# A change to a kernel

A Trainium2 kernel in raw Bass. Each change is traced through the code before it is run; then its result is given, and at the end why.

## The inputs

From the reference program:

~~~python
kernel_name = 'mk_rec_standalone_d1_rec_r8_ae1365'
_drawn_inputs = setup_inputs
def setup_inputs(seed: int=0):
    np.random.seed(seed)
    _w = jnp.asarray
    def _rec_inputs():
        import jax
        import jax.numpy as jnp
        _rk = jax.random.key(seed)
        r_interactions = jnp.stack([jax.random.randint(jax.random.fold_in(jax.random.fold_in(_rk, 1), 0), (2048,), 1, 9997, jnp.int32), jax.random.randint(jax.random.fold_in(jax.random.fold_in(_rk, 1), 1), (2048,), 7, 1250, jnp.int32)], axis=1)
        return r_interactions
    r_interactions = _rec_inputs()
    def _L0_rec_setup():
        import jax, jax.numpy as jnp
        import numpy as np
        NUM_USERS = 12500
        NUM_ITEMS = 1250
        USER_DIM = 32
        ITEM_DIM = 32
        H1 = 128
        H2 = 128
        BATCH = 512
        key = jax.random.key(seed)
        ks = jax.random.split(key, 10)
        interactions = jax.random.randint(ks[0], (BATCH, 2), 0, NUM_ITEMS, dtype=jnp.int64)
        users_emb_w = jax.random.normal(ks[1], (NUM_USERS, USER_DIM), dtype=jnp.float32)
        items_emb_w = jax.random.normal(ks[2], (NUM_ITEMS, ITEM_DIM), dtype=jnp.float32)
        d_in = USER_DIM + ITEM_DIM
        w1 = jax.random.normal(ks[3], (H1, d_in), dtype=jnp.float32) / np.sqrt(d_in)
        b1 = jnp.zeros((H1,), dtype=jnp.float32)
        w2 = jax.random.normal(ks[4], (H2, H1), dtype=jnp.float32) / np.sqrt(H1)
        b2 = jnp.zeros((H2,), dtype=jnp.float32)
        head_in = NUM_ITEMS + H2
        w_head = jax.random.normal(ks[5], (NUM_ITEMS, head_in), dtype=jnp.float32) / np.sqrt(head_in)
        b_head = jnp.zeros((NUM_ITEMS,), dtype=jnp.float32)
        return {'interactions': interactions, 'users_emb_w': users_emb_w, 'items_emb_w': items_emb_w, 'w1': w1, 'b1': b1, 'w2': w2, 'b2': b2, 'w_head': w_head, 'b_head': b_head}
    _L0_rec_all = _L0_rec_setup()
    _L0_rec_in = {k: v for k, v in _L0_rec_all.items() if k in ('users_emb_w', 'items_emb_w', 'w1', 'b1', 'w2', 'b2', 'w_head', 'b_head')}
    del _L0_rec_all
    return {'r_interactions': r_interactions, 'L0_rec_users_emb_w': _L0_rec_in['users_emb_w'], 'L0_rec_items_emb_w': _L0_rec_in['items_emb_w'], 'L0_rec_w1': _L0_rec_in['w1'], 'L0_rec_b1': _L0_rec_in['b1'], 'L0_rec_w2': _L0_rec_in['w2'], 'L0_rec_b2': _L0_rec_in['b2'], 'L0_rec_w_head': _L0_rec_in['w_head'], 'L0_rec_b_head': _L0_rec_in['b_head']}
def setup_inputs(seed=0):
    import zlib
    import numpy as np
    out = dict(_drawn_inputs(seed))
    spreads = {'L0_rec_b1': (0.0, 0.8), 'L0_rec_b2': (0.0, 0.762), 'L0_rec_b_head': (0.0, 0.1)}
    factors = {}
    for name, (base, spread) in spreads.items():
        noise = np.random.default_rng([zlib.crc32(name.encode()), seed]).standard_normal(out[name].shape)
        drawn = base * np.exp(spread * noise) if base else spread * noise
        out[name] = jnp.asarray(drawn.astype(out[name].dtype))
    for name, factor in factors.items():
        out[name] = (out[name] * factor).astype(out[name].dtype)
    return out
~~~

## The kernel

This version passes the check below.

~~~python
from contextlib import ExitStack
import concourse.bass as bass
from concourse import mybir
P = 128
BANK = 512
J = 2
IN_FLIGHT = 4
ALU = mybir.AluOpType
ACT = mybir.ActivationFunctionType
F32 = mybir.dt.float32
F32R = mybir.dt.float32r
I32 = mybir.dt.int32
def rec_head_kernel(nc, pairs, user_rows, item_rows, w1T, b1, w2T, b2, w_hiddenT, b_head, out):
    B = pairs.shape[0]
    UD = user_rows.shape[1]
    K1, H1 = w1T.shape
    H2, N = w_hiddenT.shape
    ID = K1 - UD
    ITEM_ROW = ID + N
    ROW = UD + ITEM_ROW
    TILES = B // P
    GROUPS = TILES // J
    GP = J * P
    chunks = [(c, min(BANK, N - c)) for c in range(0, N, BANK)]
    BANKS = len(chunks)
    assert B % (P * J) == 0 and H1 == P and H2 == P and 2 * K1 == P and item_rows.shape[1] == ITEM_ROW
    assert GROUPS % 2 == 0 and GROUPS >= 6 and IN_FLIGHT == 2 * J
    pairs_v = pairs.rearrange("(p t) c -> p (t c)", p=P)
    out_v = out.rearrange("(p t) n -> p (t n)", p=P)
    with ExitStack() as ctx:
        def sb(name, shape, dt):
            return ctx.enter_context(nc.sbuf_tensor(name, shape, dt))
        def psum(name, shape, dt):
            return ctx.enter_context(nc.psum_tensor(name, shape, dt))
        def sem(name):
            return ctx.enter_context(nc.semaphore(name))
        rows = sb("rows", [P, TILES * ROW], F32)
        idx = sb("idx", [P, TILES * 2], I32)
        ident = sb("ident", [P, P], F32)
        w1T_f = sb("w1T_f", [2 * K1, H1], F32)
        w1T_hi = sb("w1T_hi", [2 * K1, H1], F32R)
        w1T_lo = sb("w1T_lo", [2 * K1, H1], F32R)
        w2T_sb = sb("w2T_sb", [H1, H2], F32)
        b1_sb = sb("b1_sb", [H1, 1], F32)
        b2_sb = sb("b2_sb", [H2, 1], F32)
        w_hid_f = sb("w_hid_f", [H2, N], F32)
        w_hid_hi = sb("w_hid_hi", [H2, N], F32R)
        w_hid_lo = sb("w_hid_lo", [H2, N], F32R)
        bias_f = sb("bias_f", [2, N], F32)
        bias_hi = sb("bias_hi", [2, N], F32R)
        bias_parts = sb("bias_parts", [P, N], F32R)
        bias_sel = sb("bias_sel", [P, P], F32R)
        bias_all = sb("bias_all", [P, N], F32)
        ones = sb("ones", [1, P], F32)
        minus_on_lo = sb("minus_on_lo", [2, 1], F32)
        warm = sb("warm", [P, 1], F32)
        emb = sb("emb", [P, J * 2 * K1], F32)
        embT = sb("embT", [2 * K1, GP], F32R)
        h1T = sb("h1T", [H1, GP], F32)
        h2T_f = sb("h2T_f", [H2, GP], F32)
        h2T_hi = sb("h2T_hi", [H2, GP], F32R)
        h2T_lo = sb("h2T_lo", [H2, GP], F32R)
        acc = [psum(f"acc{s}", [P, BANKS * BANK], F32) for s in range(J)]
        ps_in = psum("ps_in", [P, BANK], F32)
        ps_l2 = psum("ps_l2", [P, BANK], F32)
        s_idx = sem("s_idx")
        s_w1 = sem("s_w1")
        s_w2 = sem("s_w2")
        s_b12 = sem("s_b12")
        s_hidden = sem("s_hidden")
        s_bhead = sem("s_bhead")
        s_rows = [sem(f"s_rows{i}") for i in range(IN_FLIGHT)]
        s_zero = sem("s_zero")
        s_ident = sem("s_ident")
        s_const = sem("s_const")
        s_w1_parts = sem("s_w1_parts")
        s_hid_hi = sem("s_hid_hi")
        s_hid_lo = sem("s_hid_lo")
        s_bias_parts = sem("s_bias_parts")
        s_bias_spread = sem("s_bias_spread")
        s_bias_all = sem("s_bias_all")
        s_biased = sem("s_biased")
        s_emb_hi = sem("s_emb_hi")
        s_emb = sem("s_emb")
        s_xT = sem("s_xT")
        s_embT = sem("s_embT")
        s_l1 = sem("s_l1")
        s_h1 = sem("s_h1")
        s_l2 = sem("s_l2")
        s_h2 = sem("s_h2")
        s_h2_lo = sem("s_h2_lo")
        s_acc_free = sem("s_acc_free")
        s_acc = sem("s_acc")
        s_prob = sem("s_prob")
        s_out = sem("s_out")
        s_last_acc = sem("s_last_acc")
        s_last_sum = sem("s_last_sum")
        s_last_prob = sem("s_last_prob")
        def logits(t):
            return rows[:, bass.ds(t * ROW + K1, N)]
        def last_logits(c, n):
            at = (TILES - 1) * ROW + K1 + c
            return rows[:, at:at + n]
        block = ctx.enter_context(nc.Block())
        @block.sync
        def _(sp):
            sp.dma_start(idx[:], pairs_v).then_inc(s_idx, 16)
            sp.dma_start(bias_f[:], b_head.rearrange("(a n) -> a n", a=1).to_broadcast((2, N))).then_inc(s_bhead, 16)
            sp.dma_start(w1T_f[0:K1, :], w1T).then_inc(s_w1, 16)
            sp.dma_start(w2T_sb[:], w2T).then_inc(s_w2, 16)
            with sp.Fori(0, TILES - 1) as t:
                sp.wait_ge(s_prob, t + 1)
                sp.dma_start(out_v[:, bass.ds(t * N, N)], logits(t)).then_inc(s_out, 16)
            for i, (c, n) in enumerate(chunks):
                sp.wait_ge(s_last_prob, i + 1)
                at = (TILES - 1) * N + c
                sp.dma_start(out_v[:, at:at + n], last_logits(c, n)).then_inc(s_out, 16)
            sp.wait_ge(s_out, 16 * (TILES - 1 + BANKS))
        @block.gpsimd
        def _(pool):
            nc.gpsimd.memset(ident[:], 0.0).then_inc(s_zero, 1)
            pool.wait_ge(s_zero, 1)
            nc.gpsimd.affine_select(out=ident[:], in_=ident[:], compare_op=ALU.not_equal, fill=1.0, base=0,
                                    pattern=[[-1, P]], channel_multiplier=1).then_inc(s_ident, 1)
            pool.wait_ge(s_idx, 16)
            for t in range(TILES):
                landed = s_rows[t % IN_FLIGHT]
                if t >= IN_FLIGHT:
                    pool.wait_ge(landed, 32 * (t // IN_FLIGHT))
                at = t * ROW
                nc.gpsimd.indirect_dma_start(
                    out=rows[:, at + UD:at + ROW], out_offset=None, in_=item_rows,
                    in_offset=bass.IndirectOffsetOnAxis(ap=idx[:, 2 * t + 1:2 * t + 2], axis=0),
                ).then_inc(landed, 16)
                nc.gpsimd.indirect_dma_start(
                    out=rows[:, at:at + UD], out_offset=None, in_=user_rows,
                    in_offset=bass.IndirectOffsetOnAxis(ap=idx[:, 2 * t:2 * t + 1], axis=0),
                ).then_inc(landed, 16)
        @block.vector
        def _(dve):
            nc.vector.memset(ones[:], 1.0).then_inc(s_const, 1)
            nc.vector.memset(warm[:], 0.0).then_inc(s_const, 1)
            nc.vector.memset(minus_on_lo[:], -1.0).then_inc(s_const, 1)
            nc.vector.memset(bias_sel[:].bitcast(F32), 0.0).then_inc(s_const, 1)
            nc.vector.memset(bias_parts[:].bitcast(F32), 0.0).then_inc(s_acc_free, 1)
            dve.wait_ge(s_const, 4)
            nc.vector.memset(minus_on_lo[0:1, :], 0.0).then_inc(s_const, 1)
            nc.vector.memset(bias_sel[0:2, :].bitcast(F32), 1.0).then_inc(s_const, 1)
            dve.wait_ge(s_w1, 32)
            nc.vector.tensor_copy(w1T_hi[:], w1T_f[:]).then_inc(s_w1_parts, 1)
            dve.wait_ge(s_w1_parts, 1)
            nc.vector.tensor_tensor(w1T_lo[:], w1T_f[:], w1T_hi[:].bitcast(F32), ALU.subtract).then_inc(s_w1_parts, 1)
            dve.wait_ge(s_bhead, 16)
            dve.wait_ge(s_const, 6)
            dve.wait_ge(s_acc_free, 1)
            nc.vector.tensor_copy(bias_hi[:], bias_f[:]).then_inc(s_bias_parts, 1)
            dve.wait_ge(s_bias_parts, 1)
            nc.vector.scalar_tensor_tensor(
                out=bias_parts[0:2, :], in0=bias_hi[:].bitcast(F32), scalar=minus_on_lo[:], in1=bias_f[:],
                op0=ALU.mult, op1=ALU.add).then_inc(s_bias_parts, 1)
            dve.wait_ge(s_hid_hi, 1)
            nc.vector.tensor_tensor(w_hid_lo[:], w_hid_f[:], w_hid_hi[:].bitcast(F32),
                                    ALU.subtract).then_inc(s_hid_lo, 1)
            def split_embeddings(g, first, nth):
                for j in range(J):
                    dve.wait_ge(s_rows[first + j], nth * 32)
                tiles = rows[:, bass.ds(g * J * ROW, J * ROW)].rearrange("p (j r) -> p j r", j=J)[:, :, 0:K1]
                parts = emb[:].rearrange("p (j s k) -> p j s k", j=J, s=2)
                nc.vector.tensor_copy(parts[:, :, 0, :].bitcast(F32R), tiles).then_inc(s_emb_hi, 1)
                dve.wait_ge(s_emb_hi, g + 1)
                nc.vector.tensor_tensor(parts[:, :, 1, :], tiles, parts[:, :, 0, :], ALU.subtract).then_inc(s_emb, 1)
            def copy_embT(g):
                dve.wait_ge(s_xT, g + 1)
                nc.vector.tensor_copy(embT[:], ps_in[:, 0:GP]).then_inc(s_embT, 1)
            def split_h2(g, j):
                dve.wait_ge(s_h2, g * J + j + 1)
                at = slice(j * P, (j + 1) * P)
                nc.vector.tensor_tensor(h2T_lo[:, at], h2T_f[:, at], h2T_hi[:, at].bitcast(F32),
                                        ALU.subtract).then_inc(s_h2_lo, 1)
            def add_rows(g, j):
                t = g * J + j
                dve.wait_ge(s_acc, t + 1)
                nc.vector.tensor_tensor(logits(t), acc[j][:, 0:N], logits(t), ALU.add).then_inc(s_acc_free, 1)
            def add_bias(t):
                nc.vector.tensor_tensor(logits(t), logits(t), bias_all[:], ALU.add).then_inc(s_biased, 1)
            def step(g, first, nth):
                split_embeddings(g + 2, first, nth)
                add_rows(g, 0)
                split_h2(g + 1, 0)
                copy_embT(g + 2)
                add_rows(g, 1)
                split_h2(g + 1, 1)
            split_embeddings(0, 0, 1)
            copy_embT(0)
            dve.wait_ge(s_bias_all, 1)
            add_bias(0)
            split_embeddings(1, J, 1)
            split_h2(0, 0)
            split_h2(0, 1)
            copy_embT(1)
            add_bias(1)
            dve.wait_ge(s_biased, 1)
            add_rows(0, 0)
            split_embeddings(2, 0, 2)
            split_h2(1, 0)
            copy_embT(2)
            dve.wait_ge(s_biased, 2)
            add_rows(0, 1)
            split_h2(1, 1)
            with dve.Fori(0, (GROUPS - 4) // 2) as i:
                step(2 * i + 1, J, i + 2)
                step(2 * i + 2, 0, i + 3)
            step(GROUPS - 3, J, TILES // IN_FLIGHT)
            add_rows(GROUPS - 2, 0)
            split_h2(GROUPS - 1, 0)
            add_bias(TILES - 1)
            add_rows(GROUPS - 2, 1)
            split_h2(GROUPS - 1, 1)
            add_rows(GROUPS - 1, 0)
            dve.wait_ge(s_biased, J + 1)
            for i, (c, n) in enumerate(chunks):
                dve.wait_ge(s_last_acc, i + 1)
                nc.vector.tensor_tensor(last_logits(c, n), acc[J - 1][:, c:c + n], last_logits(c, n),
                                        ALU.add).then_inc(s_last_sum, 1)
        @block.scalar
        def _(act):
            act.dma_start(w_hid_f[:], w_hiddenT).then_inc(s_hidden, 16)
            act.dma_start(w1T_f[K1:2 * K1, :], w1T).then_inc(s_w1, 16)
            act.dma_start(b1_sb[:], b1.rearrange("(p a) -> p a", a=1)).then_inc(s_b12, 16)
            act.dma_start(b2_sb[:], b2.rearrange("(p a) -> p a", a=1)).then_inc(s_b12, 16)
            act.wait_ge(s_const, 2)
            nc.scalar.activation(warm[:], warm[:], ACT.Sigmoid)
            act.wait_ge(s_hidden, 16)
            nc.scalar.activation(w_hid_hi[:], w_hid_f[:], ACT.Copy).then_inc(s_hid_hi, 1)
            act.wait_ge(s_bias_spread, 1)
            nc.scalar.activation(bias_all[:], acc[1][:, 0:N], ACT.Copy).then_inc(s_bias_all, 1)
            def relu_1(g):
                act.wait_ge(s_l1, g + 1)
                nc.scalar.activation(h1T[:], ps_in[:, 0:GP], ACT.Relu, bias=b1_sb[:]).then_inc(s_h1, 1)
            def relu_2(j):
                at = slice(j * P, (j + 1) * P)
                nc.scalar.activation(h2T_hi[:, at], ps_l2[:, at], ACT.Relu, bias=b2_sb[:])
                nc.scalar.activation(h2T_f[:, at], ps_l2[:, at], ACT.Relu, bias=b2_sb[:]).then_inc(s_h2, 1)
            def sigmoid(g, j):
                t = g * J + j
                act.wait_ge(s_acc_free, t + 1 + J)
                nc.scalar.activation(logits(t), logits(t), ACT.Sigmoid).then_inc(s_prob, 1)
            def step(g, with_l1):
                act.wait_ge(s_l2, g + 2)
                act.wait_ge(s_acc, g * J + 1)
                relu_2(0)
                sigmoid(g, 0)
                act.wait_ge(s_acc, g * J + 2)
                relu_2(1)
                if with_l1:
                    relu_1(g + 2)
                sigmoid(g, 1)
            act.wait_ge(s_b12, 32)
            relu_1(0)
            act.wait_ge(s_bias_all, 1)
            act.sem_inc(s_acc_free, 1)
            act.wait_ge(s_l2, 1)
            relu_2(0)
            relu_2(1)
            relu_1(1)
            sigmoid(0, 0)
            act.wait_ge(s_l2, 2)
            act.wait_ge(s_acc, J)
            relu_2(0)
            relu_2(1)
            relu_1(2)
            sigmoid(0, 1)
            with act.Fori(1, GROUPS - 2) as g:
                step(g, True)
            step(GROUPS - 2, False)
            sigmoid(GROUPS - 1, 0)
            for i, (c, n) in enumerate(chunks):
                act.wait_ge(s_last_sum, i + 1)
                nc.scalar.activation(last_logits(c, n), last_logits(c, n), ACT.Sigmoid).then_inc(s_last_prob, 1)
        @block.tensor
        def _(pe):
            def transpose(g):
                pe.wait_ge(s_emb, g + 1)
                for j in range(J):
                    last = nc.tensor.transpose(ps_in[:, j * P:(j + 1) * P], emb[:, j * P:(j + 1) * P], ident[:])
                last.then_inc(s_xT, 1)
            def layer_1(g):
                pe.wait_ge(s_embT, g + 1)
                nc.tensor.matmul(ps_in[:, 0:GP], w1T_hi[:], embT[:], start=True, stop=False)
                nc.tensor.matmul(ps_in[:, 0:GP], w1T_lo[:], embT[:], start=False, stop=True).then_inc(s_l1, 1)
            def layer_2(g):
                pe.wait_ge(s_h1, g + 1)
                nc.tensor.matmul(ps_l2[:, 0:GP], w2T_sb[:], h1T[:], start=True, stop=True).then_inc(s_l2, 1)
            def products(j):
                at = slice(j * P, (j + 1) * P)
                return [(h2T_hi[:, at], w_hid_hi), (h2T_hi[:, at], w_hid_lo), (h2T_lo[:, at], w_hid_hi)]
            def head(g, j, with_bias):
                t = g * J + j
                pe.wait_ge(s_acc_free, t + 1)
                pe.wait_ge(s_h2_lo, t + 1)
                terms = products(j) + ([(bias_sel[:], bias_parts)] if with_bias else [])
                for k, (h, w) in enumerate(terms):
                    for c, n in chunks:
                        last = nc.tensor.matmul(acc[j][:, c:c + n], h, w[:, c:c + n],
                                                start=(k == 0), stop=(k == len(terms) - 1))
                last.then_inc(s_acc, 1)
            def last_head():
                pe.wait_ge(s_acc_free, TILES)
                pe.wait_ge(s_h2_lo, TILES)
                terms = products(J - 1)
                for c, n in chunks:
                    for k, (h, w) in enumerate(terms):
                        last = nc.tensor.matmul(acc[J - 1][:, c:c + n], h, w[:, c:c + n],
                                                start=(k == 0), stop=(k == len(terms) - 1))
                    last.then_inc(s_last_acc, 1)
            def step(g, with_bias, with_l1):
                head(g, 0, with_bias)
                layer_2(g + 1)
                if with_l1:
                    transpose(g + 2)
                head(g, 1, with_bias)
                if with_l1:
                    layer_1(g + 2)
            pe.wait_ge(s_const, 1)
            pe.wait_ge(s_bhead, 16)
            for c, n in chunks:
                last = nc.tensor.matmul(acc[1][:, c:c + n], ones[:], bias_f[0:1, c:c + n], start=True, stop=True)
            last.then_inc(s_bias_spread, 1)
            pe.wait_ge(s_ident, 1)
            transpose(0)
            pe.wait_ge(s_w1_parts, 2)
            layer_1(0)
            pe.wait_ge(s_w2, 16)
            layer_2(0)
            transpose(1)
            pe.wait_ge(s_hid_lo, 1)
            pe.wait_ge(s_bias_parts, 2)
            head(0, 0, False)
            layer_1(1)
            head(0, 1, False)
            layer_2(1)
            transpose(2)
            layer_1(2)
            with pe.Fori(1, GROUPS - 2) as g:
                step(g, True, True)
            step(GROUPS - 2, True, False)
            head(GROUPS - 1, 0, True)
            last_head()
def kernel(r_interactions, L0_rec_users_emb_w, L0_rec_items_emb_w, L0_rec_w1, L0_rec_b1, L0_rec_w2, L0_rec_b2,
           L0_rec_w_head, L0_rec_b_head):
    import numpy as np
    import concourse.bacc as bacc
    from concourse.bass_utils import run_bass_kernel_spmd
    n_items = L0_rec_w_head.shape[0]
    head = np.asarray(L0_rec_w_head)
    arrays = {
        "pairs": np.asarray(r_interactions),
        "user_rows": np.asarray(L0_rec_users_emb_w),
        "item_rows": np.concatenate([np.asarray(L0_rec_items_emb_w), head[:, :n_items].T], axis=1),
        "w1T": np.asarray(L0_rec_w1).T,
        "b1": np.asarray(L0_rec_b1),
        "w2T": np.asarray(L0_rec_w2).T,
        "b2": np.asarray(L0_rec_b2),
        "w_hiddenT": head[:, n_items:].T,
        "b_head": np.asarray(L0_rec_b_head),
    }
    arrays = {name: np.ascontiguousarray(a) for name, a in arrays.items()}
    nc = bacc.Bacc("TRN2", target_bir_lowering=False, num_devices=1)
    args = [nc.dram_tensor(name, a.shape, mybir.dt.from_np(a.dtype), kind="ExternalInput").ap()
            for name, a in arrays.items()]
    args.append(nc.dram_tensor("probs", (r_interactions.shape[0], n_items), F32, kind="ExternalOutput").ap())
    rec_head_kernel(nc, *args)
    r = run_bass_kernel_spmd(nc, [arrays], core_ids=[0])
    return r.results[0]["probs"]
~~~

## The check

Each version is built for the chip and then run in the instruction-level simulator with its race detector on. The run must end, and the outputs must be finite and agree with the reference within bounds. A version can fail by a data race, a semaphore race, a deadlock, NaN or inf, wrong values, a read of memory that it has not written, or a refusal by the build. The simulator fills memory that was never written with NaN and refuses most reads of bytes that still belong to an earlier tile.

## Change 1, to the kernel above

~~~diff
--- before.py
+++ after.py
@@ -3,7 +3,7 @@
 from concourse import mybir
 P = 128
 BANK = 512
-J = 2
+SLOTS = 2
 IN_FLIGHT = 4
 ALU = mybir.AluOpType
 ACT = mybir.ActivationFunctionType
@@ -19,14 +19,16 @@
     ITEM_ROW = ID + N
     ROW = UD + ITEM_ROW
     TILES = B // P
-    GROUPS = TILES // J
-    GP = J * P
+    LAST = TILES - 1
+    BP = 125
+    BC = N // BP
     chunks = [(c, min(BANK, N - c)) for c in range(0, N, BANK)]
     BANKS = len(chunks)
-    assert B % (P * J) == 0 and H1 == P and H2 == P and 2 * K1 == P and item_rows.shape[1] == ITEM_ROW
-    assert GROUPS % 2 == 0 and GROUPS >= 6 and IN_FLIGHT == 2 * J
+    assert B % P == 0 and H1 == P and H2 == P and K1 <= P and item_rows.shape[1] == ITEM_ROW
+    assert BP * BC == N and TILES > IN_FLIGHT
     pairs_v = pairs.rearrange("(p t) c -> p (t c)", p=P)
     out_v = out.rearrange("(p t) n -> p (t n)", p=P)
+    bias_v = b_head.rearrange("(p c) -> p c", p=BP)
     with ExitStack() as ctx:
         def sb(name, shape, dt):
             return ctx.enter_context(nc.sbuf_tensor(name, shape, dt))
@@ -37,85 +39,79 @@
         rows = sb("rows", [P, TILES * ROW], F32)
         idx = sb("idx", [P, TILES * 2], I32)
         ident = sb("ident", [P, P], F32)
-        w1T_f = sb("w1T_f", [2 * K1, H1], F32)
-        w1T_hi = sb("w1T_hi", [2 * K1, H1], F32R)
-        w1T_lo = sb("w1T_lo", [2 * K1, H1], F32R)
+        w1T_sb = sb("w1T_sb", [K1, H1], F32)
         w2T_sb = sb("w2T_sb", [H1, H2], F32)
         b1_sb = sb("b1_sb", [H1, 1], F32)
         b2_sb = sb("b2_sb", [H2, 1], F32)
         w_hid_f = sb("w_hid_f", [H2, N], F32)
         w_hid_hi = sb("w_hid_hi", [H2, N], F32R)
         w_hid_lo = sb("w_hid_lo", [H2, N], F32R)
-        bias_f = sb("bias_f", [2, N], F32)
-        bias_hi = sb("bias_hi", [2, N], F32R)
+        bias_f = sb("bias_f", [BP, BC], F32)
+        bias_hi = sb("bias_hi", [BP, BC], F32R)
+        bias_lo = sb("bias_lo", [BP, BC], F32R)
         bias_parts = sb("bias_parts", [P, N], F32R)
         bias_sel = sb("bias_sel", [P, P], F32R)
-        bias_all = sb("bias_all", [P, N], F32)
-        ones = sb("ones", [1, P], F32)
-        minus_on_lo = sb("minus_on_lo", [2, 1], F32)
         warm = sb("warm", [P, 1], F32)
-        emb = sb("emb", [P, J * 2 * K1], F32)
-        embT = sb("embT", [2 * K1, GP], F32R)
-        h1T = sb("h1T", [H1, GP], F32)
-        h2T_f = sb("h2T_f", [H2, GP], F32)
-        h2T_hi = sb("h2T_hi", [H2, GP], F32R)
-        h2T_lo = sb("h2T_lo", [H2, GP], F32R)
-        acc = [psum(f"acc{s}", [P, BANKS * BANK], F32) for s in range(J)]
-        ps_in = psum("ps_in", [P, BANK], F32)
-        ps_l2 = psum("ps_l2", [P, BANK], F32)
+        embT = sb("embT", [K1, P], F32)
+        h1T = sb("h1T", [H1, P], F32)
+        h2T_f = sb("h2T_f", [H2, P], F32)
+        h2T_hi = [sb(f"h2T_hi{s}", [H2, P], F32R) for s in range(SLOTS)]
+        h2T_lo = [sb(f"h2T_lo{s}", [H2, P], F32R) for s in range(SLOTS)]
+        acc = [psum(f"acc{s}", [P, BANKS * BANK], F32) for s in range(SLOTS)]
+        ps_x = psum("ps_x", [P, BANK], F32)
+        ps_h = psum("ps_h", [P, BANK], F32)
         s_idx = sem("s_idx")
         s_w1 = sem("s_w1")
         s_w2 = sem("s_w2")
         s_b12 = sem("s_b12")
         s_hidden = sem("s_hidden")
         s_bhead = sem("s_bhead")
-        s_rows = [sem(f"s_rows{i}") for i in range(IN_FLIGHT)]
+        s_rows = [sem(f"s_rows{t}") for t in range(TILES)]
         s_zero = sem("s_zero")
         s_ident = sem("s_ident")
         s_const = sem("s_const")
-        s_w1_parts = sem("s_w1_parts")
         s_hid_hi = sem("s_hid_hi")
         s_hid_lo = sem("s_hid_lo")
-        s_bias_parts = sem("s_bias_parts")
-        s_bias_spread = sem("s_bias_spread")
-        s_bias_all = sem("s_bias_all")
-        s_biased = sem("s_biased")
-        s_emb_hi = sem("s_emb_hi")
-        s_emb = sem("s_emb")
+        s_bias_split = sem("s_bias_split")
+        s_bias_row = sem("s_bias_row")
         s_xT = sem("s_xT")
         s_embT = sem("s_embT")
         s_l1 = sem("s_l1")
         s_h1 = sem("s_h1")
         s_l2 = sem("s_l2")
+        s_h2_hi = sem("s_h2_hi")
         s_h2 = sem("s_h2")
         s_h2_lo = sem("s_h2_lo")
-        s_acc_free = sem("s_acc_free")
         s_acc = sem("s_acc")
+        s_sum = sem("s_sum")
         s_prob = sem("s_prob")
         s_out = sem("s_out")
         s_last_acc = sem("s_last_acc")
         s_last_sum = sem("s_last_sum")
         s_last_prob = sem("s_last_prob")
-        def logits(t):
-            return rows[:, bass.ds(t * ROW + K1, N)]
-        def last_logits(c, n):
-            at = (TILES - 1) * ROW + K1 + c
-            return rows[:, at:at + n]
+        def embedding(t):
+            return rows[:, t * ROW:t * ROW + K1]
+        def logits(t, c=0, n=N):
+            return rows[:, t * ROW + K1 + c:t * ROW + K1 + c + n]
         block = ctx.enter_context(nc.Block())
         @block.sync
         def _(sp):
             sp.dma_start(idx[:], pairs_v).then_inc(s_idx, 16)
-            sp.dma_start(bias_f[:], b_head.rearrange("(a n) -> a n", a=1).to_broadcast((2, N))).then_inc(s_bhead, 16)
-            sp.dma_start(w1T_f[0:K1, :], w1T).then_inc(s_w1, 16)
+            sp.dma_start(bias_f[:], bias_v).then_inc(s_bhead, 16)
+            sp.dma_start(w1T_sb[:], w1T).then_inc(s_w1, 16)
             sp.dma_start(w2T_sb[:], w2T).then_inc(s_w2, 16)
-            with sp.Fori(0, TILES - 1) as t:
+            sp.wait_ge(s_const, 3)
+            sp.wait_ge(s_bias_split, 2)
+            for r, part in enumerate((bias_hi, bias_lo)):
+                sp.dma_start(bias_parts[r:r + 1, :].bitcast(F32).rearrange("a (p c) -> a p c", p=BP),
+                             part[:].bitcast(F32)).then_inc(s_bias_row, 16)
+            for t in range(LAST):
                 sp.wait_ge(s_prob, t + 1)
-                sp.dma_start(out_v[:, bass.ds(t * N, N)], logits(t)).then_inc(s_out, 16)
+                sp.dma_start(out_v[:, t * N:(t + 1) * N], logits(t)).then_inc(s_out, 16)
             for i, (c, n) in enumerate(chunks):
                 sp.wait_ge(s_last_prob, i + 1)
-                at = (TILES - 1) * N + c
-                sp.dma_start(out_v[:, at:at + n], last_logits(c, n)).then_inc(s_out, 16)
-            sp.wait_ge(s_out, 16 * (TILES - 1 + BANKS))
+                sp.dma_start(out_v[:, LAST * N + c:LAST * N + c + n], logits(LAST, c, n)).then_inc(s_out, 16)
+            sp.wait_ge(s_out, 16 * (LAST + BANKS))
         @block.gpsimd
         def _(pool):
             nc.gpsimd.memset(ident[:], 0.0).then_inc(s_zero, 1)
@@ -124,228 +120,146 @@
                                     pattern=[[-1, P]], channel_multiplier=1).then_inc(s_ident, 1)
             pool.wait_ge(s_idx, 16)
             for t in range(TILES):
-                landed = s_rows[t % IN_FLIGHT]
                 if t >= IN_FLIGHT:
-                    pool.wait_ge(landed, 32 * (t // IN_FLIGHT))
+                    pool.wait_ge(s_rows[t - IN_FLIGHT], 32)
                 at = t * ROW
                 nc.gpsimd.indirect_dma_start(
                     out=rows[:, at + UD:at + ROW], out_offset=None, in_=item_rows,
                     in_offset=bass.IndirectOffsetOnAxis(ap=idx[:, 2 * t + 1:2 * t + 2], axis=0),
-                ).then_inc(landed, 16)
+                ).then_inc(s_rows[t], 16)
                 nc.gpsimd.indirect_dma_start(
                     out=rows[:, at:at + UD], out_offset=None, in_=user_rows,
                     in_offset=bass.IndirectOffsetOnAxis(ap=idx[:, 2 * t:2 * t + 1], axis=0),
-                ).then_inc(landed, 16)
+                ).then_inc(s_rows[t], 16)
         @block.vector
         def _(dve):
-            nc.vector.memset(ones[:], 1.0).then_inc(s_const, 1)
             nc.vector.memset(warm[:], 0.0).then_inc(s_const, 1)
-            nc.vector.memset(minus_on_lo[:], -1.0).then_inc(s_const, 1)
             nc.vector.memset(bias_sel[:].bitcast(F32), 0.0).then_inc(s_const, 1)
-            nc.vector.memset(bias_parts[:].bitcast(F32), 0.0).then_inc(s_acc_free, 1)
-            dve.wait_ge(s_const, 4)
-            nc.vector.memset(minus_on_lo[0:1, :], 0.0).then_inc(s_const, 1)
+            nc.vector.memset(bias_parts[:].bitcast(F32), 0.0).then_inc(s_const, 1)
+            dve.wait_ge(s_const, 3)
             nc.vector.memset(bias_sel[0:2, :].bitcast(F32), 1.0).then_inc(s_const, 1)
-            dve.wait_ge(s_w1, 32)
-            nc.vector.tensor_copy(w1T_hi[:], w1T_f[:]).then_inc(s_w1_parts, 1)
-            dve.wait_ge(s_w1_parts, 1)
-            nc.vector.tensor_tensor(w1T_lo[:], w1T_f[:], w1T_hi[:].bitcast(F32), ALU.subtract).then_inc(s_w1_parts, 1)
             dve.wait_ge(s_bhead, 16)
-            dve.wait_ge(s_const, 6)
-            dve.wait_ge(s_acc_free, 1)
-            nc.vector.tensor_copy(bias_hi[:], bias_f[:]).then_inc(s_bias_parts, 1)
-            dve.wait_ge(s_bias_parts, 1)
-            nc.vector.scalar_tensor_tensor(
-                out=bias_parts[0:2, :], in0=bias_hi[:].bitcast(F32), scalar=minus_on_lo[:], in1=bias_f[:],
-                op0=ALU.mult, op1=ALU.add).then_inc(s_bias_parts, 1)
+            nc.vector.tensor_copy(bias_hi[:], bias_f[:]).then_inc(s_bias_split, 1)
+            dve.wait_ge(s_bias_split, 1)
+            nc.vector.tensor_tensor(bias_lo[:], bias_f[:], bias_hi[:].bitcast(F32),
+                                    ALU.subtract).then_inc(s_bias_split, 1)
             dve.wait_ge(s_hid_hi, 1)
             nc.vector.tensor_tensor(w_hid_lo[:], w_hid_f[:], w_hid_hi[:].bitcast(F32),
                                     ALU.subtract).then_inc(s_hid_lo, 1)
-            def split_embeddings(g, first, nth):
-                for j in range(J):
-                    dve.wait_ge(s_rows[first + j], nth * 32)
-                tiles = rows[:, bass.ds(g * J * ROW, J * ROW)].rearrange("p (j r) -> p j r", j=J)[:, :, 0:K1]
-                parts = emb[:].rearrange("p (j s k) -> p j s k", j=J, s=2)
-                nc.vector.tensor_copy(parts[:, :, 0, :].bitcast(F32R), tiles).then_inc(s_emb_hi, 1)
-                dve.wait_ge(s_emb_hi, g + 1)
-                nc.vector.tensor_tensor(parts[:, :, 1, :], tiles, parts[:, :, 0, :], ALU.subtract).then_inc(s_emb, 1)
-            def copy_embT(g):
-                dve.wait_ge(s_xT, g + 1)
-                nc.vector.tensor_copy(embT[:], ps_in[:, 0:GP]).then_inc(s_embT, 1)
-            def split_h2(g, j):
-                dve.wait_ge(s_h2, g * J + j + 1)
-                at = slice(j * P, (j + 1) * P)
-                nc.vector.tensor_tensor(h2T_lo[:, at], h2T_f[:, at], h2T_hi[:, at].bitcast(F32),
+            def copy_embT(t):
+                dve.wait_ge(s_xT, t + 1)
+                nc.vector.tensor_copy(embT[:], ps_x[0:K1, 0:P]).then_inc(s_embT, 1)
+            def split_h2(t):
+                dve.wait_ge(s_h2, t + 1)
+                nc.vector.tensor_tensor(h2T_lo[t % SLOTS][:], h2T_f[:], h2T_hi[t % SLOTS][:].bitcast(F32),
                                         ALU.subtract).then_inc(s_h2_lo, 1)
-            def add_rows(g, j):
-                t = g * J + j
+            def add_rows(t):
                 dve.wait_ge(s_acc, t + 1)
-                nc.vector.tensor_tensor(logits(t), acc[j][:, 0:N], logits(t), ALU.add).then_inc(s_acc_free, 1)
-            def add_bias(t):
-                nc.vector.tensor_tensor(logits(t), logits(t), bias_all[:], ALU.add).then_inc(s_biased, 1)
-            def step(g, first, nth):
-                split_embeddings(g + 2, first, nth)
-                add_rows(g, 0)
-                split_h2(g + 1, 0)
-                copy_embT(g + 2)
-                add_rows(g, 1)
-                split_h2(g + 1, 1)
-            split_embeddings(0, 0, 1)
+                nc.vector.tensor_tensor(logits(t), acc[t % SLOTS][:, 0:N], logits(t), ALU.add).then_inc(s_sum, 1)
             copy_embT(0)
-            dve.wait_ge(s_bias_all, 1)
-            add_bias(0)
-            split_embeddings(1, J, 1)
-            split_h2(0, 0)
-            split_h2(0, 1)
             copy_embT(1)
-            add_bias(1)
-            dve.wait_ge(s_biased, 1)
-            add_rows(0, 0)
-            split_embeddings(2, 0, 2)
-            split_h2(1, 0)
-            copy_embT(2)
-            dve.wait_ge(s_biased, 2)
-            add_rows(0, 1)
-            split_h2(1, 1)
-            with dve.Fori(0, (GROUPS - 4) // 2) as i:
-                step(2 * i + 1, J, i + 2)
-                step(2 * i + 2, 0, i + 3)
-            step(GROUPS - 3, J, TILES // IN_FLIGHT)
-            add_rows(GROUPS - 2, 0)
-            split_h2(GROUPS - 1, 0)
-            add_bias(TILES - 1)
-            add_rows(GROUPS - 2, 1)
-            split_h2(GROUPS - 1, 1)
-            add_rows(GROUPS - 1, 0)
-            dve.wait_ge(s_biased, J + 1)
+            split_h2(0)
+            for t in range(TILES):
+                if t >= 1:
+                    add_rows(t - 1)
+                if t + 1 < TILES:
+                    split_h2(t + 1)
+                if t + 2 < TILES:
+                    copy_embT(t + 2)
             for i, (c, n) in enumerate(chunks):
                 dve.wait_ge(s_last_acc, i + 1)
-                nc.vector.tensor_tensor(last_logits(c, n), acc[J - 1][:, c:c + n], last_logits(c, n),
+                nc.vector.tensor_tensor(logits(LAST, c, n), acc[LAST % SLOTS][:, c:c + n], logits(LAST, c, n),
                                         ALU.add).then_inc(s_last_sum, 1)
         @block.scalar
         def _(act):
             act.dma_start(w_hid_f[:], w_hiddenT).then_inc(s_hidden, 16)
-            act.dma_start(w1T_f[K1:2 * K1, :], w1T).then_inc(s_w1, 16)
             act.dma_start(b1_sb[:], b1.rearrange("(p a) -> p a", a=1)).then_inc(s_b12, 16)
             act.dma_start(b2_sb[:], b2.rearrange("(p a) -> p a", a=1)).then_inc(s_b12, 16)
-            act.wait_ge(s_const, 2)
+            act.wait_ge(s_const, 1)
             nc.scalar.activation(warm[:], warm[:], ACT.Sigmoid)
             act.wait_ge(s_hidden, 16)
             nc.scalar.activation(w_hid_hi[:], w_hid_f[:], ACT.Copy).then_inc(s_hid_hi, 1)
-            act.wait_ge(s_bias_spread, 1)
-            nc.scalar.activation(bias_all[:], acc[1][:, 0:N], ACT.Copy).then_inc(s_bias_all, 1)
-            def relu_1(g):
-                act.wait_ge(s_l1, g + 1)
-                nc.scalar.activation(h1T[:], ps_in[:, 0:GP], ACT.Relu, bias=b1_sb[:]).then_inc(s_h1, 1)
-            def relu_2(j):
-                at = slice(j * P, (j + 1) * P)
-                nc.scalar.activation(h2T_hi[:, at], ps_l2[:, at], ACT.Relu, bias=b2_sb[:])
-                nc.scalar.activation(h2T_f[:, at], ps_l2[:, at], ACT.Relu, bias=b2_sb[:]).then_inc(s_h2, 1)
-            def sigmoid(g, j):
-                t = g * J + j
-                act.wait_ge(s_acc_free, t + 1 + J)
+            def relu_1(t):
+                act.wait_ge(s_l1, t + 1)
+                nc.scalar.activation(h1T[:], ps_h[:, 0:P], ACT.Relu, bias=b1_sb[:]).then_inc(s_h1, 1)
+            def relu_2(t):
+                act.wait_ge(s_l2, t + 1)
+                nc.scalar.activation(h2T_hi[t % SLOTS][:], ps_h[:, P:2 * P], ACT.Relu,
+                                     bias=b2_sb[:]).then_inc(s_h2_hi, 1)
+                nc.scalar.activation(h2T_f[:], ps_h[:, P:2 * P], ACT.Relu, bias=b2_sb[:]).then_inc(s_h2, 1)
+            def sigmoid(t):
+                act.wait_ge(s_sum, t + 1)
                 nc.scalar.activation(logits(t), logits(t), ACT.Sigmoid).then_inc(s_prob, 1)
-            def step(g, with_l1):
-                act.wait_ge(s_l2, g + 2)
-                act.wait_ge(s_acc, g * J + 1)
-                relu_2(0)
-                sigmoid(g, 0)
-                act.wait_ge(s_acc, g * J + 2)
-                relu_2(1)
-                if with_l1:
-                    relu_1(g + 2)
-                sigmoid(g, 1)
             act.wait_ge(s_b12, 32)
             relu_1(0)
-            act.wait_ge(s_bias_all, 1)
-            act.sem_inc(s_acc_free, 1)
-            act.wait_ge(s_l2, 1)
             relu_2(0)
-            relu_2(1)
-            relu_1(1)
-            sigmoid(0, 0)
-            act.wait_ge(s_l2, 2)
-            act.wait_ge(s_acc, J)
-            relu_2(0)
-            relu_2(1)
-            relu_1(2)
-            sigmoid(0, 1)
-            with act.Fori(1, GROUPS - 2) as g:
-                step(g, True)
-            step(GROUPS - 2, False)
-            sigmoid(GROUPS - 1, 0)
+            for t in range(TILES):
+                if t + 1 < TILES:
+                    relu_1(t + 1)
+                    relu_2(t + 1)
+                if t >= 1:
+                    sigmoid(t - 1)
             for i, (c, n) in enumerate(chunks):
                 act.wait_ge(s_last_sum, i + 1)
-                nc.scalar.activation(last_logits(c, n), last_logits(c, n), ACT.Sigmoid).then_inc(s_last_prob, 1)
+                nc.scalar.activation(logits(LAST, c, n), logits(LAST, c, n), ACT.Sigmoid).then_inc(s_last_prob, 1)
         @block.tensor
         def _(pe):
-            def transpose(g):
-                pe.wait_ge(s_emb, g + 1)
-                for j in range(J):
-                    last = nc.tensor.transpose(ps_in[:, j * P:(j + 1) * P], emb[:, j * P:(j + 1) * P], ident[:])
-                last.then_inc(s_xT, 1)
-            def layer_1(g):
-                pe.wait_ge(s_embT, g + 1)
-                nc.tensor.matmul(ps_in[:, 0:GP], w1T_hi[:], embT[:], start=True, stop=False)
-                nc.tensor.matmul(ps_in[:, 0:GP], w1T_lo[:], embT[:], start=False, stop=True).then_inc(s_l1, 1)
-            def layer_2(g):
-                pe.wait_ge(s_h1, g + 1)
-                nc.tensor.matmul(ps_l2[:, 0:GP], w2T_sb[:], h1T[:], start=True, stop=True).then_inc(s_l2, 1)
-            def products(j):
-                at = slice(j * P, (j + 1) * P)
-                return [(h2T_hi[:, at], w_hid_hi), (h2T_hi[:, at], w_hid_lo), (h2T_lo[:, at], w_hid_hi)]
-            def head(g, j, with_bias):
-                t = g * J + j
-                pe.wait_ge(s_acc_free, t + 1)
+            def transpose(t):
+                pe.wait_ge(s_rows[t], 32)
+                nc.tensor.transpose(ps_x[0:K1, 0:P], embedding(t), ident[:]).then_inc(s_xT, 1)
+            def layer_1(t):
+                pe.wait_ge(s_embT, t + 1)
+                if t >= 1:
+                    pe.wait_ge(s_h2, t)
+                nc.tensor.matmul(ps_h[:, 0:P], w1T_sb[:], embT[:], start=True, stop=True).then_inc(s_l1, 1)
+            def layer_2(t):
+                pe.wait_ge(s_h1, t + 1)
+                nc.tensor.matmul(ps_h[:, P:2 * P], w2T_sb[:], h1T[:], start=True, stop=True).then_inc(s_l2, 1)
+            def one_pass(t, h, w, first, end):
+                for c, n in chunks:
+                    last = nc.tensor.matmul(acc[t % SLOTS][:, c:c + n], h, w[:, c:c + n], start=first, stop=end)
+                return last
+            def head(t):
+                s = t % SLOTS
+                if t >= SLOTS:
+                    pe.wait_ge(s_sum, t - SLOTS + 1)
+                one_pass(t, bias_sel[:], bias_parts, True, False)
+                if t + 1 < TILES:
+                    layer_2(t + 1)
+                pe.wait_ge(s_h2_hi, t + 1)
+                one_pass(t, h2T_hi[s][:], w_hid_hi, False, False)
+                if t + 2 < TILES:
+                    transpose(t + 2)
+                one_pass(t, h2T_hi[s][:], w_hid_lo, False, False)
                 pe.wait_ge(s_h2_lo, t + 1)
-                terms = products(j) + ([(bias_sel[:], bias_parts)] if with_bias else [])
-                for k, (h, w) in enumerate(terms):
-                    for c, n in chunks:
-                        last = nc.tensor.matmul(acc[j][:, c:c + n], h, w[:, c:c + n],
-                                                start=(k == 0), stop=(k == len(terms) - 1))
-                last.then_inc(s_acc, 1)
-            def last_head():
-                pe.wait_ge(s_acc_free, TILES)
-                pe.wait_ge(s_h2_lo, TILES)
-                terms = products(J - 1)
+                one_pass(t, h2T_lo[s][:], w_hid_hi, False, True).then_inc(s_acc, 1)
+                if t + 2 < TILES:
+                    layer_1(t + 2)
+            def last_head(t):
+                s = t % SLOTS
+                pe.wait_ge(s_sum, t - SLOTS + 1)
+                pe.wait_ge(s_h2_hi, t + 1)
+                pe.wait_ge(s_h2_lo, t + 1)
+                terms = [(bias_sel, bias_parts), (h2T_hi[s], w_hid_hi), (h2T_hi[s], w_hid_lo), (h2T_lo[s], w_hid_hi)]
                 for c, n in chunks:
                     for k, (h, w) in enumerate(terms):
-                        last = nc.tensor.matmul(acc[J - 1][:, c:c + n], h, w[:, c:c + n],
+                        last = nc.tensor.matmul(acc[s][:, c:c + n], h[:], w[:, c:c + n],
                                                 start=(k == 0), stop=(k == len(terms) - 1))
                     last.then_inc(s_last_acc, 1)
-            def step(g, with_bias, with_l1):
-                head(g, 0, with_bias)
-                layer_2(g + 1)
-                if with_l1:
-                    transpose(g + 2)
-                head(g, 1, with_bias)
-                if with_l1:
-                    layer_1(g + 2)
-            pe.wait_ge(s_const, 1)
-            pe.wait_ge(s_bhead, 16)
-            for c, n in chunks:
-                last = nc.tensor.matmul(acc[1][:, c:c + n], ones[:], bias_f[0:1, c:c + n], start=True, stop=True)
-            last.then_inc(s_bias_spread, 1)
             pe.wait_ge(s_ident, 1)
             transpose(0)
-            pe.wait_ge(s_w1_parts, 2)
+            pe.wait_ge(s_w1, 16)
             layer_1(0)
             pe.wait_ge(s_w2, 16)
             layer_2(0)
             transpose(1)
+            layer_1(1)
+            pe.wait_ge(s_const, 4)
+            pe.wait_ge(s_bias_row, 32)
             pe.wait_ge(s_hid_lo, 1)
-            pe.wait_ge(s_bias_parts, 2)
-            head(0, 0, False)
-            layer_1(1)
-            head(0, 1, False)
-            layer_2(1)
-            transpose(2)
-            layer_1(2)
-            with pe.Fori(1, GROUPS - 2) as g:
-                step(g, True, True)
-            step(GROUPS - 2, True, False)
-            head(GROUPS - 1, 0, True)
-            last_head()
+            for t in range(LAST):
+                head(t)
+            last_head(LAST)
 def kernel(r_interactions, L0_rec_users_emb_w, L0_rec_items_emb_w, L0_rec_w1, L0_rec_b1, L0_rec_w2, L0_rec_b2,
            L0_rec_w_head, L0_rec_b_head):
     import numpy as np
~~~

### Trace

1. The diff, hunk by hunk.
 - Constants: `J` becomes `SLOTS = 2`; groups go, and the work runs per tile. `LAST = 15`, `BP = 125`, `BC = 10` for B = 2048, N = 1250.
 - SBUF: split w1, `bias_all`, `ones`, `emb` and `minus_on_lo` go. `w1T_sb`, `bias_f/hi/lo [125,10]`, a single `h2T_f [128,128]`, and two slots each of `h2T_hi`/`h2T_lo` appear.
 - PSUM: `acc0`, `acc1` (3 banks each), `ps_x` and `ps_h` (1 bank each), 8 in all.
 - Semaphores: one `s_rows` per tile; `s_bias_split`, `s_bias_row`, `s_h2_hi` and `s_sum` are new.
 - sync: two SBUF-to-SBUF DMAs fill rows 0 and 1 of `bias_parts`; the output loop is unrolled.
 - gpsimd: waits `s_rows[t - 4]` at 32.
 - vector, scalar, tensor: per-tile loops in new orders.

2. Constants. ROW = 32 + 32 + 1250 = 1314 and K1 = 64. The assertions hold: 125 * 10 = 1250, 16 > 4. SBUF shrinks apart from small tensors, so no sum is needed.

3. Bias setup. `s_const` is raised only by DVE, in order: warm, `bias_sel`, `bias_parts`, then, after `wait_ge(s_const, 3)`, `bias_sel[0:2]`. ACT waits 1 for warm, SP waits 3 for the zeroed `bias_parts`, PE waits 4. `s_bias_split` is 1 after hi and 2 after lo, and SP waits 2. The two row DMAs give 32, and PE waits `s_bias_row` at 32, the full sum of both.
 The destination view is one partition with steps 10 and 1 inside its row. The Trainium skill forbids later dims that step whole partitions; none does here. The source takes 125 partitions from dim 0. Shapes are (1,125,10) against (125,10), with 1250 elements and the same order on both sides; whether the builder wants equal ranks is not settled by the printed lines. Both sides are F32 after the bitcast, so the HWDGE queue makes no cast. Rows 2..127 are zero and `bias_sel` has ones in rows 0 and 1, so the product is hi + lo.

4. Gathers. Each `s_rows[t]` receives exactly 32, and both waiters wait 32, so no partial sum can satisfy them. `transpose(t)` waits there. Does `add_rows(t)`, now that DVE no longer waits on rows, see the gather? It waits `s_acc >= t + 1`, raised by a matmul issued after `transpose(t)` on PE. The order carries over.

5. `ps_x` and `embT`. `transpose(t+2)` in `head(t)` overwrites `ps_x`, read by `copy_embT(t+1)`. PE passed `wait_ge(s_embT, t + 2)` in `layer_1(t+1)` at the end of `head(t-1)`; for t = 0 that is the startup `layer_1(1)`. `copy_embT(t+2)` overwrites `embT`, read by `layer_1(t+1)`, and waits for the later transpose; PE matmuls complete in program order. Closed. The transpose takes [128,64] to [64,128] in fp32, which fits `ps_x[0:K1, 0:P]`.

6. `ps_h`. `layer_1(t)` writes columns 0..127, `relu_1(t)` reads them, `layer_2(t)` waits `s_h1 >= t+1` and writes 128..255, and both `relu_2(t)` activations read them. `layer_1(t+1)` waits `s_h2 >= t+1`, raised by the second. Every write into that bank therefore follows the previous read, so there is no bank collision. Each matmul there is a single complete group, so clearing the bank's bits loses no partial sum. `h1T` is rewritten by `relu_1(t+1)` after `s_l1 >= t+2`, whose matmul follows `layer_2(t)` on PE.

7. `acc`. `head(2)` waits `s_sum >= 1` (`add_rows(0)`), `head(8)` waits 7, `head(14)` waits 13, and `last_head(15)` waits 14 (`add_rows(13)`). Each covers the last reader of its slot. The interleaved `layer_2` and `transpose` write other banks, so the open group in `acc` keeps its bits.

8. `h2T_hi` and `h2T_lo` slots. `relu_2(t+1)` writes slot (t+1)%2, last read by `head(t-1)`. It waits `s_l2 >= t+2`, from a matmul issued in `head(t)` after all of `head(t-1)`. `split_h2(t+1)` follows `s_h2 >= t+2`, later still. Closed.

9. `h2T_f` has one slot. It is written by the second activation of `relu_2(t+1)` on ACT and read by `split_h2(t)` on DVE. Is the overwrite held until the read is finished? Its waits are `s_l1 >= t+2` (through `relu_1(t+1)`) and `s_l2 >= t+2`.
 Middle trip, t = 7: `relu_2(8)` needs `layer_1(8)`, which waits `s_embT >= 9`, raised by `copy_embT(8)`. DVE's loop at index 6 runs `add_rows(5)`, `split_h2(7)`, `copy_embT(8)`. The copy is behind `split_h2(7)`, so the order holds.
 Last trip, t = 14: `relu_2(15)` needs `copy_embT(15)`, at index 13 behind `split_h2(14)`. It holds.

10. First trip, t = 0. The DVE prologue is `copy_embT(0)`, `copy_embT(1)`, `split_h2(0)`: here the copy stands before the split. `layer_1(1)` waits `s_embT >= 2` and `s_h2 >= 1`; the first comes from `copy_embT(1)`, the second from ACT's `relu_2(0)`. Neither follows `split_h2(0)`.
 Can another wait save it? PE then waits `s_const` 4, `s_bias_row` 32 and `s_hid_lo` 1, all due to work earlier than the copies. `head(0)` skips the `s_sum` wait, runs the bias pass and issues `layer_2(1)`, which waits `s_h1 >= 2`. Only afterwards come `s_h2_hi >= 1` and, near the end, `pe.wait_ge(s_h2_lo, t + 1)`, the sole wait on `split_h2(0)`. ACT runs `relu_1(1)` and `relu_2(1)` before any sigmoid, so `s_sum` does not help either.
 Thus `h2T_f[:]` is read by `split_h2(0)` after `s_h2 >= 1` and rewritten by `relu_2(1)` after `s_l2 >= 2`, with no path from read to write. In time the split is short and `relu_2(1)` comes after a bias pass, so the values would probably survive; the ordering is still missing.

11. Progress. At DVE index t, `add_rows(t-1)` needs `head(t-1)`, whose `s_h2_lo >= t` came from index t-2; `split_h2(t+1)` needs `layer_2(t+1)`, early in `head(t)`; `copy_embT(t+2)` needs the transpose before the `s_h2_lo` wait in `head(t)`. `layer_1(t+2)` then finds `s_embT` t+3 and `s_h2` t+2 reachable. The tail raises `s_last_acc` three times, and `s_out` reaches 16 * 18. No cycle appears.

12. Weighing. The steady loop is ordered, since `copy_embT(t+1)` sits behind `split_h2(t)`; the prologue reverses that pair, and the single `h2T_f` has an unordered read and write for tile 0 against tile 1. That gap is present on every schedule. The rank difference in the bias DMA is a lesser uncertainty. The forecast is a data race on `h2T_f`.

Verdict before the run: it fails with a data race (chance of passing: 8 in 100).

### Result

The version failed with a data race.

~~~text
RaceCondition: Single-core race (core 0)
WRITE(h2T_f) without proper synchronization with prior op READ(h2T_f) which is DVE instruction #10, but this WRITE is only synchronized with DVE instructions through #9.
Prior Instruction I-231 : DVE TensorTensor wait:S[s_h2]>=1 out=[dt.float32r@h2T_lo0_set:[[128, 128], [1, 128]]] in=[dt.float32@h2T_f_set:[[128, 128], [1, 128]], dt.float32@h2T_hi0_set:[[128, 128], [1, 128]]] op=AluOpType.subtract  update:S[s_h2_lo]++1
Current Instruction I-345 : ACT Activation out=[dt.float32@h2T_f_set:[[128, 128], [1, 128]]] in=[dt.float32@ps_h_set+128:[[512, 128], [1, 128]], dt.float32@b2_sb_set:[[1, 128], [1, 1]], 1, 0] func=ActivationFunctionType.Relu  update:S[s_h2]++1
~~~

## Trying a fix

Step 10 found this fault: DVE #10 is `split_h2(0)`, reading `h2T_f` after `s_h2` reaches 1; I-345 is the second activation of `relu_2(1)`; #9 is `copy_embT(1)`. Putting the split before that copy makes `s_embT >= 2` cover the read, as in the loop.

~~~diff
--- before.py
+++ after.py
@@ -158,6 +158,6 @@
                 nc.vector.tensor_tensor(logits(t), acc[t % SLOTS][:, 0:N], logits(t), ALU.add).then_inc(s_sum, 1)
             copy_embT(0)
+            split_h2(0)
             copy_embT(1)
-            split_h2(0)
             for t in range(TILES):
                 if t >= 1:
~~~

`relu_2(1)` now follows `layer_1(1)`, whose `s_embT >= 2` comes from a copy behind `split_h2(0)` on DVE. The split needs only `copy_embT(0)`, `layer_2(0)` and `relu_2(0)`, none of which waits for the second copy, so no cycle arises. No count or space changes, and later tiles already have this order. The remaining risk is a wrong value or a later race that the stopped run hid. Chance of passing: 92 in 100.

The patched version passed the check.

The pass confirms that the two exchanged lines remove the race and that nothing behind it fails the check; the patched version was not run on a chip. It cures the fault by order, and gives up `copy_embT(1)` running ahead of tile 0's split. A wait on `s_h2_lo` in `layer_1(t)` is another place, untested. "The split needs only" three calls leaves out at least `relu_1(0)` and `layer_1(0)`; neither waits for the second copy.

## Why change 1 failed

The rule that decides the case comes from the code and the message: a rewrite by another engine than the reader's needs a wait, direct or through other engines, that reaches the last read of the old contents. An order on an earlier instruction of the reader's queue does not reach it. The Trainium skill says that engines run in parallel and synchronize only through semaphores, so a chip lacks the order too. Wrong values there are possible; not run.

In the passing kernel, group 1's `relu_2` calls followed `act.wait_ge(s_acc, J)`, and each head waited on `s_h2_lo` before it raised `s_acc`.

The trace in hindsight. Step 10 decided it by comparing the prologue's order with the loop's. Recounting gives the same indices as steps 9 and 10. The patched version's pass shows that the build and simulator accept the unequal ranks of the bias DMA, left open in step 3, and that the progress argued in step 11 holds with the two prologue calls exchanged. Step 10's remark that the values "would probably survive" rests on a guess about timing and stays open; not run.

To carry over. When a change merges per-slot scratch into one tile and leans on the order of another engine's queue, check the prologue separately: there a copy issued before the read can release the next writer too early.
